# Stores paired over the whole run, with separate semaphores for stored and loaded slots

A Trainium2 kernel in Tile, reviewed for correctness before it was run.

## The reference

~~~python
import numpy as np
import jax
import jax.numpy as jnp
def _softmax(x, axis=-1):
    return jax.nn.softmax(x, axis=axis)
def _gelu(x):
    return jax.nn.gelu(x, approximate=True)
def _silu(x):
    return jax.nn.silu(x)
def _sigmoid(x):
    return jax.nn.sigmoid(x)
def _layernorm(x, axis=-1, eps=1e-05):
    m = jnp.mean(x, axis=axis, keepdims=True)
    v = jnp.var(x, axis=axis, keepdims=True)
    return (x - m) / jnp.sqrt(v + eps)
def _scatter_add(tgt, idx, src, axis=0):
    return tgt.at[idx].add(src)
def _segment_sum(src, seg, n):
    return jax.ops.segment_sum(src, seg, n)
kernel_name = 'mk_cond_resid_d1_seqx_r2_f87d8e'
def setup_inputs(seed: int=0):
    np.random.seed(seed)
    _w = jnp.asarray
    def _rec_inputs():
        import jax
        import jax.numpy as jnp
        _rk = jax.random.key(seed)
        x = -7.109e-05 + 0.9999 * jax.random.normal(jax.random.fold_in(_rk, 1), (128, 128, 1024), jnp.float32)
        _lenS = 128 - jax.random.randint(jax.random.fold_in(_rk, 7), (128,), 0, max(1, 128 // 4) + 1, jnp.int32)
        _lenS2 = 128 - jax.random.randint(jax.random.fold_in(_rk, 8), (128,), 0, max(1, 128 // 4) + 1, jnp.int32)
        itok_B_0_7 = jax.random.randint(jax.random.fold_in(_rk, 11), (128,), 0, 8, jnp.int32)
        return (x, itok_B_0_7)
    x, itok_B_0_7 = _rec_inputs()
    def _L0_cond_setup():
        import jax, jax.numpy as jnp
        import numpy as np
        B, C, D, T, N_SUBJECTS = (128, 128, 128, 1024, 8)
        key = jax.random.key(seed)
        kx, ks, kw = jax.random.split(key, 3)
        x = jax.random.normal(kx, (B, C, T), dtype=jnp.float32)
        subjects = jax.random.randint(ks, (B,), 0, N_SUBJECTS, dtype=jnp.int64)
        weights = jax.random.normal(kw, (N_SUBJECTS, C, D), dtype=jnp.float32) * (1.0 / C ** 0.5)
        return {'x': x, 'subjects': subjects, 'weights': weights}
    _L0_cond_all = _L0_cond_setup()
    _L0_cond_in = {k: v for k, v in _L0_cond_all.items() if k in ('weights',)}
    del _L0_cond_all
    return {'x': x, 'itok_B_0_7': itok_B_0_7, 'L0_cond_weights': _L0_cond_in['weights']}
def reference(x, itok_B_0_7, L0_cond_weights):
    import jax
    import jax.numpy as jnp
    def _L0_cond_ref(x, subjects, weights):
        import jax, jax.numpy as jnp
        import numpy as np
        B, C, D, T, N_SUBJECTS = (128, 128, 128, 1024, 8)
        w = weights[subjects]
        out = jnp.einsum('bct,bcd->bdt', x, w)
        return out
    x = x + _L0_cond_ref(x, itok_B_0_7, L0_cond_weights)
    return x
_drawn_inputs = setup_inputs
def setup_inputs(seed=0):
    import zlib
    import numpy as np
    out = dict(_drawn_inputs(seed))
    spreads = {}
    factors = {}
    for name, (base, spread) in spreads.items():
        noise = np.random.default_rng([zlib.crc32(name.encode()), seed]).standard_normal(out[name].shape)
        drawn = base * np.exp(spread * noise) if base else spread * noise
        out[name] = jnp.asarray(drawn.astype(out[name].dtype))
    for name, factor in factors.items():
        out[name] = (out[name] * factor).astype(out[name].dtype)
    return out
~~~

## The kernel before

This version passed the check below.

~~~python
from contextlib import ExitStack
import concourse.bass as bass
import concourse.tile as tile
from concourse import mybir
from concourse._compat import with_exitstack
F32 = mybir.dt.float32
I32 = mybir.dt.int32
ALU = mybir.AluOpType
G = 2
H = 2
N = 512
SLOTS = 12
P_SLOTS = 2
BEHIND = 4
LAST = 8
PAIR = 2
DMA = 16
IDLE = 3
ROWS = 4
ALIGN = 4096
QUEUES = {mybir.EngineType.SP: "qSPDynamicHW", mybir.EngineType.Activation: "qActDynamicHW"}
def transfer(nc, engine, out, in_):
    later, nc._always_lower_symbolic_ap = nc._always_lower_symbolic_ap, False
    ins, outs = engine.lower_ap_dma(in_), engine.lower_ap_dma(out)
    nc._always_lower_symbolic_ap = later
    return engine.add_instruction(
        mybir.InstDMACopy(
            name=nc.get_next_instruction_name(),
            engine=engine.engine,
            ins=ins,
            outs=outs,
            mode="Copy",
            cce_op=ALU.bypass,
            queue=QUEUES[engine.engine],
        )
    )
@with_exitstack
def kernel_body(
    ctx: ExitStack,
    tc: tile.TileContext,
    x: bass.AP,
    subjects: bass.AP,
    weights: bass.AP,
    out: bass.AP,
):
    nc = tc.nc
    B, C, T = x.shape
    S, _, D = weights.shape
    NT = B // (G * H)
    def sbuf(name, *shape, dtype=F32):
        return ctx.enter_context(nc.sbuf_tensor(name, list(shape), dtype)).ap()
    room = -(nc.sbuf_base + -nc.sbuf_base % 32) % ALIGN
    if room:
        sbuf("room", C, room // 4)
    x_all = sbuf("x_all", C, SLOTS * H * G * T)
    xs = [
        x_all[:, i * H * G * T : (i + 1) * H * G * T].rearrange("c (q t) -> c q t", t=T)
        for i in range(SLOTS)
    ]
    w_all = sbuf("w_all", C, S, D)
    ws = [sbuf(f"w{i}", C, 1, D) for i in range(H * G)]
    zeros = sbuf("zeros", C, N)
    given, near, wrap = (sbuf(name, 1, B, dtype=I32) for name in ("given", "near", "wrap"))
    index = sbuf("index", 1, B + H * G, dtype=I32)
    ps = [
        ctx.enter_context(nc.psum_tensor(f"ps{i}", [D, G, T], F32)).ap() for i in range(P_SLOTS)
    ]
    s_given = tc.alloc_semaphore("s_given")
    s_wall = tc.alloc_semaphore("s_wall")
    s_index = tc.alloc_semaphore("s_index")
    s_zeros = tc.alloc_semaphore("s_zeros")
    s_product = tc.alloc_semaphore("s_product")
    s_added = tc.alloc_semaphore("s_added")
    s_ready = tc.alloc_semaphore("s_ready")
    s_go = tc.alloc_semaphore("s_go")
    s_slot = [tc.alloc_semaphore(f"s_slot{k}") for k in range(SLOTS)]
    s_head = tc.alloc_semaphore("s_head")
    def emptied(i):
        turns = i // SLOTS
        return DMA * (H * G + 1) * turns - (DMA * G if i >= SLOTS and i % SLOTS == 0 else 0)
    def load(engine, i, q):
        transfer(
            nc,
            engine,
            xs[i % SLOTS][:, q, :],
            x[i * H * G + q].rearrange("(a r) t -> a (r t)", r=ROWS),
        ).then_inc(s_head if i * H * G + q < G else s_slot[i % SLOTS], DMA)
    def store(i, n):
        at = i % SLOTS * H * G * T
        return transfer(
            nc,
            nc.sync,
            out[i * H * G : (i + n) * H * G].rearrange("g d t -> d g t"),
            x_all[:, at : at + n * H * G * T].rearrange("d (o t) -> d o t", o=n),
        )
    def subjects_of(i):
        _, subject = nc.values_load_multi_w_load_instructions(
            index[0:1, i] if isinstance(i, slice) else index[0:1, bass.ds(i * (H * G), H * G)],
            engines=[mybir.EngineType.DVE],
            min_val=0,
            max_val=S - 1,
            skip_runtime_bounds_check_because="the index is clamped on the chip above",
        )
        return subject
    def place(h, subject):
        for q in range(h * G, (h + 1) * G):
            copy = nc.vector.tensor_copy(ws[q], w_all[:, bass.ds(subject[q], 1), :])
        copy.then_inc(s_go, 1)
    def multiply(slot, h):
        nc.tensor.wait_ge(s_go, 1).then_inc(s_go, -1)
        nc.tensor.wait_ge(s_ready, 1).then_inc(s_ready, -1)
        for q in range(h * G, (h + 1) * G):
            for t in range(0, T, N):
                at = slot * (H * G * T) + (q * T + t)
                mm = nc.tensor.matmul(
                    ps[h][:, q % G, t : t + N],
                    ws[q][:, 0, :],
                    x_all[:, bass.ds(at, N)],
                    start=True,
                    stop=True,
                )
        mm.then_inc(s_product, 1)
    def add(slot, h):
        mine = x_all[:, bass.ds(slot * (H * G * T) + h * G * T, G * T)]
        nc.vector.wait_ge(s_product, 1).then_inc(s_product, -1)
        nc.vector.tensor_tensor(
            mine, ps[h].rearrange("d g t -> d (g t)"), mine, ALU.add
        ).then_inc(s_added, 1)
    with tc.tile_critical():
        nc.sync.dma_start(given, subjects.rearrange("(o b) -> o b", o=1)).then_inc(s_given, DMA)
        nc.sync.dma_start(w_all, weights.rearrange("s c d -> c s d")).then_inc(s_wall, DMA)
        nc.vector.memset(zeros, 0.0).then_inc(s_zeros, 1)
        nc.tensor.wait_ge(s_zeros, 1)
        for _ in range(IDLE):
            nc.tensor.matmul(
                ps[P_SLOTS - 1][:, G - 1, :N], zeros[:, :D], zeros, start=True, stop=True
            )
        nc.vector.memset(index[:, B:], 0).then_inc(s_index, 1)
        nc.vector.wait_ge(s_given, DMA)
        nc.vector.tensor_scalar(near, given, -S, S - 1, ALU.max, ALU.min).then_inc(s_index, 1)
        nc.vector.wait_ge(s_index, 2)
        nc.vector.tensor_scalar(wrap, near, 0, S, ALU.is_lt, ALU.mult).then_inc(s_index, 1)
        nc.vector.wait_ge(s_index, 3)
        nc.vector.tensor_tensor(index[:, :B], near, wrap, ALU.add).then_inc(s_index, 1)
        for i in range(NT):
            if i >= SLOTS:
                nc.scalar.wait_ge(s_slot[i % SLOTS], emptied(i))
            for q in range(H * G):
                load(nc.scalar, i, q)
        for i in range(NT):
            if i == 0:
                nc.gpsimd.wait_ge(s_head, DMA * G).then_inc(s_ready, 1)
                nc.gpsimd.wait_ge(s_slot[0], DMA * G).then_inc(s_ready, 1)
            else:
                nc.gpsimd.wait_ge(s_slot[i % SLOTS], emptied(i) + DMA * H * G).then_inc(s_ready, H)
        for i in [*range(NT - SLOTS), *range(NT - SLOTS, NT, PAIR)]:
            n = 1 if i < NT - SLOTS else PAIR
            nc.sync.wait_ge(s_added, (i + n + (BEHIND if i < NT - LAST else 0)) * H)
            if i + n < NT:
                store(i, n).then_inc(s_slot[i % SLOTS], DMA)
        nc.vector.wait_ge(s_index, 4)
        nc.vector.wait_ge(s_wall, DMA)
        subject = subjects_of(slice(0, H * G))
        for h in range(H):
            place(h, subject)
        with nc.vector.Fori(0, NT) as turn:
            subject = subjects_of(turn + 1)
            for h in range(H):
                add(turn % SLOTS, h)
                place(h, subject)
        with nc.tensor.Fori(0, NT) as turn:
            for h in range(H):
                multiply(turn % SLOTS, h)
    with tc.tile_critical() as waits:
        for i in range(NT - SLOTS, NT - PAIR, PAIR):
            nc.scalar.wait_ge(s_slot[i % SLOTS], emptied(i + SLOTS))
    last = store(NT - PAIR, PAIR)
    tc.add_manual_dep(
        last.ins,
        waits.name,
        mybir.DependencyInfo(mybir.DependencyClass.NoSync, mybir.DependencyReason.SCHED_ONLY),
        reason="the end of the program waits for it",
    )
_INS = ["x", "itok_B_0_7", "L0_cond_weights"]
_OUTS = [((128, 128, 1024), "float32")]
def kernel(**inputs):
    import numpy as _np
    import concourse.bacc as _bacc
    import concourse.tile as _tile
    from concourse import mybir as _mybir
    from concourse.bass_utils import run_bass_kernel_spmd as _run
    nc = _bacc.Bacc("TRN2", target_bir_lowering=False, num_devices=1)
    arrays, args = {}, []
    for name in _INS:
        a = _np.ascontiguousarray(inputs[name])
        arrays[f"in_{name}_dram"] = a
        args.append(nc.dram_tensor(f"in_{name}_dram", a.shape, _mybir.dt.from_np(a.dtype), kind="ExternalInput").ap())
    for i, (shape, dtype) in enumerate(_OUTS):
        dt = _mybir.dt.from_np(_np.dtype(dtype))
        args.append(nc.dram_tensor(f"out_{i}_dram", shape, dt, kind="ExternalOutput").ap())
    with _tile.TileContext(nc) as tc:
        kernel_body(tc, *args)
    r = _run(nc, [arrays], core_ids=[0])
    return r.results[0]["out_0_dram"]
~~~

## The change

Each store now writes two slots (eight batches, 4 MiB) in one DMA for all 32 turns, where previously only the tail was paired. Each slot pair gets its own semaphore in `s_store`, and `s_slot` counts loads alone. The load queue waits once per pair before refilling two slots. The store lag `BEHIND` drops from 4 to 3 turns to suit the coarser stores.

~~~diff
--- before.py
+++ after.py
@@ -10,11 +10,11 @@
 H = 2
 N = 512
 SLOTS = 12
 P_SLOTS = 2
-BEHIND = 4
+PAIR = 2
+BEHIND = 3
 LAST = 8
-PAIR = 2
 DMA = 16
 IDLE = 3
 ROWS = 4
 ALIGN = 4096
@@ -74,25 +74,27 @@
     s_ready = tc.alloc_semaphore("s_ready")
     s_go = tc.alloc_semaphore("s_go")
     s_slot = [tc.alloc_semaphore(f"s_slot{k}") for k in range(SLOTS)]
     s_head = tc.alloc_semaphore("s_head")
-    def emptied(i):
-        turns = i // SLOTS
-        return DMA * (H * G + 1) * turns - (DMA * G if i >= SLOTS and i % SLOTS == 0 else 0)
+    s_store = [tc.alloc_semaphore(f"s_store{k}") for k in range(SLOTS // PAIR)]
+    def stored(i):
+        return s_store[i % SLOTS // PAIR], DMA * (i // SLOTS + 1)
+    def loaded(i):
+        return s_slot[i % SLOTS], DMA * H * G * (i // SLOTS + 1) - (DMA * G if i % SLOTS == 0 else 0)
     def load(engine, i, q):
         transfer(
             nc,
             engine,
             xs[i % SLOTS][:, q, :],
             x[i * H * G + q].rearrange("(a r) t -> a (r t)", r=ROWS),
         ).then_inc(s_head if i * H * G + q < G else s_slot[i % SLOTS], DMA)
-    def store(i, n):
+    def store(i):
         at = i % SLOTS * H * G * T
         return transfer(
             nc,
             nc.sync,
-            out[i * H * G : (i + n) * H * G].rearrange("g d t -> d g t"),
-            x_all[:, at : at + n * H * G * T].rearrange("d (o t) -> d o t", o=n),
+            out[i * H * G : (i + PAIR) * H * G].rearrange("g d t -> d g t"),
+            x_all[:, at : at + PAIR * H * G * T].rearrange("d (o t) -> d o t", o=1),
         )
     def subjects_of(i):
         _, subject = nc.values_load_multi_w_load_instructions(
             index[0:1, i] if isinstance(i, slice) else index[0:1, bass.ds(i * (H * G), H * G)],
@@ -142,23 +144,22 @@
         nc.vector.tensor_scalar(wrap, near, 0, S, ALU.is_lt, ALU.mult).then_inc(s_index, 1)
         nc.vector.wait_ge(s_index, 3)
         nc.vector.tensor_tensor(index[:, :B], near, wrap, ALU.add).then_inc(s_index, 1)
         for i in range(NT):
-            if i >= SLOTS:
-                nc.scalar.wait_ge(s_slot[i % SLOTS], emptied(i))
+            if i >= SLOTS and i % PAIR == 0:
+                nc.scalar.wait_ge(*stored(i - SLOTS))
             for q in range(H * G):
                 load(nc.scalar, i, q)
         for i in range(NT):
             if i == 0:
                 nc.gpsimd.wait_ge(s_head, DMA * G).then_inc(s_ready, 1)
-                nc.gpsimd.wait_ge(s_slot[0], DMA * G).then_inc(s_ready, 1)
+                nc.gpsimd.wait_ge(*loaded(0)).then_inc(s_ready, 1)
             else:
-                nc.gpsimd.wait_ge(s_slot[i % SLOTS], emptied(i) + DMA * H * G).then_inc(s_ready, H)
-        for i in [*range(NT - SLOTS), *range(NT - SLOTS, NT, PAIR)]:
-            n = 1 if i < NT - SLOTS else PAIR
-            nc.sync.wait_ge(s_added, (i + n + (BEHIND if i < NT - LAST else 0)) * H)
-            if i + n < NT:
-                store(i, n).then_inc(s_slot[i % SLOTS], DMA)
+                nc.gpsimd.wait_ge(*loaded(i)).then_inc(s_ready, H)
+        for i in range(0, NT, PAIR):
+            nc.sync.wait_ge(s_added, (i + PAIR + (BEHIND if i < NT - LAST else 0)) * H)
+            if i + PAIR < NT:
+                store(i).then_inc(stored(i)[0], DMA)
         nc.vector.wait_ge(s_index, 4)
         nc.vector.wait_ge(s_wall, DMA)
         subject = subjects_of(slice(0, H * G))
         for h in range(H):
@@ -172,10 +173,10 @@
             for h in range(H):
                 multiply(turn % SLOTS, h)
     with tc.tile_critical() as waits:
         for i in range(NT - SLOTS, NT - PAIR, PAIR):
-            nc.scalar.wait_ge(s_slot[i % SLOTS], emptied(i + SLOTS))
-    last = store(NT - PAIR, PAIR)
+            nc.scalar.wait_ge(*stored(i))
+    last = store(NT - PAIR)
     tc.add_manual_dep(
         last.ins,
         waits.name,
         mybir.DependencyInfo(mybir.DependencyClass.NoSync, mybir.DependencyReason.SCHED_ONLY),
~~~

## The check

The check is the build for the chip, then a run in the instruction-level simulator with its race detector on. The run must end, and the outputs must be finite and agree with the reference within bounds. The ways it can end:

A. it passes
B. a data race: two accesses to the same memory (SBUF, PSUM or DRAM) that nothing orders, a PSUM bank conflict among them
C. a semaphore race: a wait that different increments can meet, or an increment or clear that is not ordered with a wait and can change what the wait sees
D. deadlock or hang: instructions wait on each other for ever, whether the build finds the cycle, the simulator stops, or the run times out
E. NaN or inf turns up in an output or on the way
F. wrong values: finite, but they differ from the reference by more than the check allows
G. a read of memory that was never written or still holds another tile's data, or an access out of bounds
H. the build refuses the kernel: no space, an operand or instruction that the hardware rules do not allow, or a check of the builder such as low-precision accumulation
I. the chip stops the program with an error

## The review, before the run

Constants: `NT` = 32, 12 slots of 4 batches, 6 slot pairs. The PE and DVE loops, PSUM tiles and index code are unchanged from a version that passed.

**Slot reuse (highest risk).** The ACT queue's loads write slots. PE and DVE read them, DVE writes them in place, and SP's store reads them.
- A refill is guarded by `if i >= SLOTS and i % PAIR == 0` and `wait_ge(*stored(i - SLOTS))`.
- Load 13 has no wait of its own. ACT issues it after the wait for load 12, and that wait covers store 0, which reads slots 0 and 1.
- `SLOTS` is even and `i` is even, so a pair never straddles the ring's end. The highest start is slot 10, covering 10 and 11.
- Store 0 follows SP's wait on `s_added`, so the refill also follows the matmul reads and the add of both slots.

**Store counts.** `stored(i)` gives semaphore `(i % 12) // 2` and value 16·(i//12+1).
- Stores 0..10 bring all six semaphores to 16, and stores 12..22 bring them to 32.
- Stores 24, 26 and 28 bring semaphores 0, 1 and 2 to 48.
- Loads 12..22 wait for 16 on semaphores 0..5. Loads 24..30 wait for 32 on semaphores 0..3.
- The closing waits cover i = 20 (semaphore 4, 32), 22 (semaphore 5, 32), and 24, 26, 28 (semaphores 0, 1, 2 at 48).
- Every store from 0 to 28 is therefore awaited once. Store 30 is the separate `last`.

**One semaphore, two DMAs in flight.** The Trainium skill's page on DMA warns that increments of overlapping transfers can fill one another's count. Store i+12 needs loads that ACT issues only after store i's full count, so stores sharing a semaphore never overlap.

**Load counts.** `loaded(i)` gives 64·(i//12+1), less 32 on slot 0 because two loads of turn 0 go to `s_head`.
- Slot 0 reaches 32, 96 and 160; slots 1 to 7 reach 64, 128 and 192, and slots 8 to 11 reach 64 and 128. These equal the waited values.
- The next turn's increments follow the Pool wait through `s_ready`, matmul, `s_product`, add, `s_added`, store, `s_store` and ACT. No earlier wait can be met by later loads.
- `s_ready` still totals 64 increments against 64 decrements.

**Adds and lag.** Store i needs turns 0..i+1 added.
- The wait is (i+5)·2 for i < 24: 10 at i = 0 and 54 at i = 22.
- It is (i+2)·2 afterwards: 52, 56, 60 and 64. The dip from 54 to 52 is harmless, since turn 25 is complete at 52.
- At i = 30, SP waits for 64 and stores nothing inside the loop, so `last` on the same queue follows all adds.

**Deadlock.** Store i needs at most turn i+4 added, hence load i+4. That load waits at most for store i−8. Load i+12 waits for store i, so the graph runs forward only. Loads 0..11 need no wait.

**Layout.** The output view is `[128, 8, 1024]` and the source is `[128, 1, 8192]`. Per partition the source order is slot i's four batches, then slot i+1's, which is the g order of the output. Both sides hold 8192 elements per partition. Mismatched shapes with equal counts were already used by the loads and by the old stores.

**Least trusted place.** `rearrange("d (o t) -> d o t", o=1)` makes one 32 KiB run per partition, where the old code cut it into 16 KiB pieces with `o=n`. The skill's DMA page speaks of trouble only for rows beyond 64 KiB, and 8192 fits a 16-bit count. The slowest dimension is 128 on both sides, so all 16 engines still take part. Descriptor counts are nowhere near the limit of 65,535.

**Also checked and safe.**
- SBUF allocation is unchanged.
- Six more semaphores make 27 in this body, small against the 256 on the core, of which some are reserved.
- No use of `emptied` or of the old store argument `n` remains.
- `PAIR` is defined at module level.
- The PSUM halves are still handed over by `s_go` and `s_product`.
- The arithmetic is the same fp32 matmul and add.
- No new memory is read before it is written: each slot is read only after its loads.

Chances: A 90, B 3, C 2, D 1, E 0.5, F 1, G 0.5, H 1.5, I 0.5.

Forecast: A

## The result

The version passed the check. It also gave the right result on a Trainium2 chip.

## Why

The pass and the correct chip result fit the counts below. No run leaves any part out, so every slip named here is reasoned from the code and was not run.

**Refilling two slots behind one wait.** The dangerous access is a load overwriting a slot that a store still reads. ACT issues loads in program order, and `if i >= SLOTS and i % PAIR == 0` puts `nc.scalar.wait_ge(*stored(i - SLOTS))` ahead of both loads of a pair. Load 12 waits for 16 on semaphore 0, which is store 0's full count. Load 13 comes later on the same queue, and store 0 read slots 0 and 1 together.

This needs an even `SLOTS`, so that no pair runs over the ring's end. It also needs the wait on the even member. With the wait on odd turns, load 12 would overwrite slot 0 with nothing ordering it after store 0.

**Two kinds of count kept apart.** One store now frees two slots and increments one semaphore, so the old count of loads and stores together no longer fits both slots of a pair. Suppose the old `emptied` formula had been kept with paired stores that increment only the even slot. Load 13 would wait for 80 on `s_slot[1]`, which holds 64 from the first loads and gets no store increment. ACT would stop there. The change moves stores to `s_store` and gives `s_slot` pure load totals.

**The exception for slot 0.** Two loads of turn 0 increment `s_head`. Slot 0 therefore reaches 32, 96 and 160, and `- (DMA * G if i % SLOTS == 0 else 0)` matches that. Without the subtraction, Pool's `wait_ge(*loaded(0))` would ask for 64 while 32 arrive. The next increments on slot 0 come from load 12. In ACT's order they follow the wait for store 0, and store 0 waits for adds that need Pool's signal. That is a cycle.

**Increments that could meet the wrong wait.** The loads of a turn that share a semaphore are waited for by their full sum alone. The next loads of that slot start after matmul, add, store and ACT's wait. Two stores that share an `s_store` semaphore are 12 turns apart. The later one needs loads that ACT issues after the earlier one's full count.

**The store's lag.** SP waits for `(i + PAIR + (BEHIND if i < NT - LAST else 0)) * H`. With `BEHIND` = 3, a store i below 24 needs turn i+4 added. Load i+12 is the first that waits for store i, so the load of turn i+4 does not wait for it. A lag of 11 would make store 0 need turn 12, whose load waits for store 0. The `LAST` cut matters too: with the lag kept at i = 28 the wait would be for 66, while `s_added` ends at 64.

**Ends.** Stores 0 to 18 are awaited by loads 12 to 30. The second critical section awaits stores 20 to 28 at 32, 32, 48, 48 and 48. Store 30 follows SP's wait for 64.

**Layout.** `o=1` merges two slots into one 8192-element row per partition. Its order is the eight batches in sequence, the order of `out[i * H * G : (i + PAIR) * H * G]`. The old single-slot store already used `o=1` with half the length.

The evidence does not settle whether the change is faster, how much margin `BEHIND` has in time, or how the final store's completion is awaited. For that last point the code shows a manual dependency and its reason string, both unchanged.

## On a chip

A simulator pass leaves open how the increments of a DMA land on silicon, where the Trainium skill's page "DMA: Bandwidth & Descriptors" says the engines finish independently and only the full count means that all data landed. The kernel's waits on DMA counts are all for full sums, and this version did give the right result on a Trainium2 chip, so that question is closed for the run made.

## The review in hindsight

The forecast was right. The deciding step was the slot-reuse paragraph: "Load 13 has no wait of its own. ACT issues it after the wait for load 12, and that wait covers store 0, which reads slots 0 and 1." It was backed by the count of every store from 0 to 28 against exactly one wait.

The place named as least trusted, the 32 KiB run from `o=1`, was a fair choice. It is the only new shape of access, and both the simulator and the chip accepted it.

There are two small gaps. The paragraph on sharing a semaphore speaks only of stores, while four loads of one turn are also in flight on one `s_slot` semaphore; what makes that safe is that `loaded` asks for their full sum and, as the paragraph on load counts says, that no later load of the slot can add to it before that wait is met. For `last`, the review shows that it follows all adds, but not what awaits its completion. That mechanism is unchanged from the version that passed.

## What to carry to other kernels

When a transfer is widened to cover several buffers, recount every semaphore that used to count one buffer: list each increment and each waited value per slot, with the first and last turns as special cases. Check that the ring length is a multiple of the group, and that the one remaining wait stands before the first member's refill on the same queue. For a store that lags behind compute, compare the furthest turn it needs with the first load that waits for it, and compare the final waited value with the final total. Where several DMAs share a semaphore, wait only for the full sum and show that no later DMA can add to it before all the increments that the wait counts have landed.
